# A change to a kernel

A Trainium2 kernel in raw Bass. Each change is traced through the code before it is run; then its result is given, and at the end why.

## The inputs

From the reference program:

~~~python
kernel_name = 'mk_prb_d1_jaxref_r8_92d24f'
~~~

The reference program's inputs, by name, type and shape:

~~~text
L0_attn_x: float32 [2, 1024, 128]
L0_attn_in_proj_w: float32 [4, 384, 128]
L0_attn_in_proj_b: float32 [4, 384]
L0_attn_out_proj_w: float32 [4, 128, 128]
L0_attn_out_proj_b: float32 [4, 128]
L0_attn_ffn1_w: float32 [4, 512, 128]
L0_attn_ffn1_b: float32 [4, 512]
L0_attn_ffn2_w: float32 [4, 128, 512]
L0_attn_ffn2_b: float32 [4, 128]
L0_attn_ln1_w: float32 [4, 128]
L0_attn_ln1_b: float32 [4, 128]
L0_attn_ln2_w: float32 [4, 128]
L0_attn_ln2_b: float32 [4, 128]
L0_attn_final_w: float32 [128]
L0_attn_final_b: float32 [128]
L0_ffn_router_w: float32 [128, 8]
L0_ffn_router_b: float32 [8]
L0_ffn_w1: float32 [8, 128, 512]
L0_ffn_b1: float32 [8, 512]
L0_ffn_w2: float32 [8, 512, 128]
L0_ffn_b2: float32 [8, 128]
~~~

## The kernel

This version passes the check below. Parts that the changes do not touch are left out, as marked.

~~~python
from contextlib import ExitStack
import concourse.bass as bass
from concourse import mybir
# ... lines 4 to 10 stand in the diff
ds = bass.ds
B, T, D, L, H, F, E = 2, 1024, 128, 4, 16, 512, 8
P = 128
HD = D // H
NT = B * T // P
# ... lines 16 to 18 left out
FT = F // P
ROWS = 64
EPS = 1e-5
QSCALE = float(HD) ** -0.5
TILES = 40
GROUP = 4
RANKS = 2 * NT
# ... lines 26 to 46 left out
CHUNKS = (("X", 0), ("X", 1), ("E", 0), ("E", 1))
# ... lines 48 to 78 left out
END = [((), k, c) for k, c in
       [("wo", 0), ("wo", 1), ("ln2", 0), ("ln2", 1)] + [("h", (k, f)) for k in (0, 1) for f in range(FT)]
       + [("y", 0), ("y", 1)]]
END_BANK = (0, 1, 2, 3, 4, 5, 6, 7, 0, 1, 2, 3, 4, 5)
END_AFTER = (0,) * 4 + (4,) * 8 + (12, 12)
def number(contents, kind, which):
    return [e[1:] for e in contents].index((kind, which))
# ... lines 86 to 95 left out
def gelus_before(b, f):
    if f is None:
        return 0
    return 1 + 7 * f if b == 1 else 5 + 7 * f
def group_of(k, b, f):
# ... lines 101 to 107 stand in the diff
        def sem(name):
            return ctx.enter_context(nc.semaphore(name))
        def dram(name, shape, dt=F32):
            return nc.dram_tensor(name, shape, dt, kind="Internal").ap()
        PS = ctx.enter_context(nc.psum_tensor("PS", [P, 8, 512], F32))
# ... lines 113 to 117 left out
        xs = dram("xs", [TILES * P, D])
        ys = dram("ys", [TILES * P, D])
        idf = sb("idf", [P, P])
        idb = sb("idb", [P, P], BF16)
        io8 = sb("io8", [P, E])
        mk1 = sb("mk1", [P, 2, P], BF16)
# ... lines 124 to 135 stand in the diff
        wR = sb("wR", [P, 2, D])
# ... lines 137 to 144 stand in the diff
        xin = sb("xin", [P, NT, D])
        xr = sb("xr", [P, NT, D])
        both = sb("both", [P, 2, NT, D])
        xe = both[:, 1, :, :]
        xc = sb("xc", [P, NT, D])
# ... lines 150 to 154 left out
        lg = sb("lg", [P, NT, E])
        v8 = sb("v8", [P, NT, E])
        i8 = sb("i8", [P, NT, E], U32)
        i8f = sb("i8f", [P, NT, E])
        gd = sb("gd", [P, NT])
        ge = sb("ge", [P, NT])
        g1 = sb("g1", [P, NT])
        g2 = sb("g2", [P, NT])
        eq = sb("eq", [P, E, RANKS])
        cum = sb("cum", [P, E, RANKS])
        lg3 = sb("lg3", [P, E, RANKS])[:, :, :]
        turns = sb("turns", [P, TILES, E])[:, :, :]
        ne = sb("ne", [P, E])
        te = sb("te", [P, E])
        ti = sb("ti", [P, E])
        off = sb("off", [P, E])
# ... lines 171 to 177 stand in the diff
        parts = sb("parts", [P, 3, 2, T], BF16)
        vsb = sb("vsb", [P, UN, TB, G * HD])
# ... lines 180 to 186 left out
        mrow = sb("mrow", [G * 3, 2, T], BF16)
        PR = sb("PR", [P, 4, 2, 512])
# ... lines 189 to 197 stand in the diff
        S = {n: sem(n) for n in names}
        c_ldl = [sem(f"c_ldl{i}") for i in range(2)]
# ... lines 200 to 212 left out
        kcov = kcon.bitcast(BF16)
        qcov = qcon.bitcast(BF16)
# ... lines 215 to 220 left out
        MISC = PS[:, 7, :]
        TURN = MISC.bitcast(BF16)[0:3 * G, 0:512]
        x0 = both[:, 0, :, :].rearrange("p t d -> p (t d)")
        xsv = xs.rearrange("(g t p) d -> g p t d", t=GROUP, p=P)
        ysv = ys.rearrange("(g t p) d -> g p t d", t=GROUP, p=P)
        def wait_apart(eng, semaphore, value):
            eng.wait_ge(semaphore, value)
            eng.sem_inc(passed, 1)
# ... lines 229 to 231 left out
        def _(sp):
            for h in range(2):
                sp.dma_start(xin[:, TB * h:TB * h + TB, :], xv[:, TB * h:TB * h + TB, :]).then_inc(S["c_x"], 16)
# ... lines 235 to 246 stand in the diff
                sp.dma_start(wA[:, :], cA[ds(q, 1), :, :].rearrange("l p n -> (l p) n")).then_inc(S["c_wA"], 16)
                sp.dma_start(wV[:, :], rA[ds(q, 1), 0, :].to_broadcast([P, D])).then_inc(S["c_wA"], 16)
# ... lines 249 to 262 stand in the diff
            weights_A(0)
            sp.wait_ge(S["c_const"], 16 * 13)
            sp.dma_start(xs.rearrange("(t p) d -> p t d", p=P), zero[:, :].unsqueeze(1).to_broadcast([P, TILES, D]))\
                .then_inc(S["c_zero"], 16)
            for b in range(B):
                for dst, src in ((kfill, kcov), (qfill, qcov)):
                    sp.dma_start(dst[b, :, 6:8, :], src).then_inc(S["c_con"], 16)
            sp.wait_ge(S["c_con"], 64)
# ... lines 271 to 275 left out
            def staging(m, row, c, parts_of):
                cols = slice(512 * c, 512 * c + 512)
                for part in parts_of:
                    wait_apart(sp, S[("s_hi", "s_mid", "s_lo")[part]], m + 1)
                    for s, dst in ((0, qfill), (1, kfill)):
                        for blocks in (Q_PARTS, K_PARTS)[s][part]:
                            n = len(range(8)[blocks])
                            sp.dma_start(dst[row, :, blocks, cols],
                                         parts[:, part, s, cols].unsqueeze(1).to_broadcast([P, n, 512]))\
                                .then_inc(c_stg[row][c], 16)
            def minus_max(n, par, half):
                wait_apart(sp, S["s_taken"], n + 1)
# ... lines 288 to 312 left out
            def reciprocals_in(f, row):
                wait_apart(sp, c_rec[row], 16 * f + 16)
                sp.dma_start(rT[:, row, :], orec[half_heads(row), :].unsqueeze(1).to_broadcast([H, HD, T]))\
# ... lines 316 to 318 left out
            def phase(p, b, f, q, base, contents):
# ... lines 320 to 322 left out
                for j in range(PH):
                    U, u, par = PH * p + j, PH * b + j, j % 2
                    minus_max(base + number(contents, "turn%d" % j, 1), par, 1)
                    if j == 0 and f is not None:
                        reciprocals_out(p, row)
                        if b == 1:
                            wait_apart(sp, S["s_taken"], base)
# ... lines 330 to 335 stand in the diff
                    outputs(u, U, 0)
# ... lines 337 to 349 stand in the diff
                        for half in range(2):
                            wait_apart(sp, S["s_s2"], 24 * U + (8, 24)[half])
                            if j == 2:
                                wait_apart(sp, c_stg[row][half], STG * (q + 1))
# ... lines 354 to 360 stand in the diff
            for c in range(2):
                staging(c, 0, c, (0, 1, 2))
# ... lines 363 to 366 left out
            minus_max(number(START, "turn0", 0), 0, 0)
            phase(0, 0, None, 0, len(START), FIRST_PLAN)
            with sp.Fori(0, L - 1, 1) as l:
                phase(2 * l + 1, 1, l, l + 1, odd_base(l), ODD_PLAN)
                phase(2 * l + 2, 0, l, l + 1, even_base(l), EVEN_PLAN)
            phase(7, 1, L - 1, None, odd_base(L - 1), LAST_PLAN)
            sums_in(8, L - 1, 1)
            reciprocals_out(8, 1)
            reciprocals_in(L - 1, 1)
            for row in range(B):
                for c in range(2):
                    sp.wait_ge(S["s_fin"], 3 * (2 * row + c) + 3)
                    sp.dma_start(ov[:, half_tiles(row, c), :], xc[:, half_tiles(row, c), :]).then_inc(S["c_out"], 16)
            sp.wait_ge(S["c_out"], 64)
        @block.gpsimd
        def _(pool):
            pool.memset(mhalf[:, :], -0.5).then_inc(S["s_ms"], 1)
            pool.memset(vbuf[:, :, :, :, :], 1.0).then_inc(S["s_ms"], 1)
            pool.memset(mx[:, :, :, :, :], -3.0e38).then_inc(S["s_ms"], 1)
            pool.wait_ge(S["s_ms"], 3)
# ... lines 387 to 399 left out
            def add_bias(which, idx, row, c, src=xr):
                pool.wait_ge(S["s_lnxc"], idx + 1)
                tiles = xr[:, half_tiles(row, c), :]
                pool.tensor_tensor(tiles, src[:, half_tiles(row, c), :], wR[:, which:which + 1, :].to_broadcast([P, 4, D]), ALU.add)\
# ... lines 404 to 407 left out
            def max_parts(U, par, half):
                n = 2 * U + half
                tiles = slice(4 * half, 4 * half + 4)
                wait_apart(pool, S["s_negm"], n + 1)
                pool.tensor_copy(mp[:, par, tiles, :, 0], negm[:, par, tiles, :]).then_inc(S["s_mpool"], 1)
                pool.wait_ge(S["s_mpool"], 4 * n + 1)
                pool.tensor_tensor(mres[:, par, tiles, :], negm[:, par, tiles, :], mp[:, par, tiles, :, 0],
                                   ALU.subtract).then_inc(S["s_mpool"], 1)
                wait_apart(pool, S["s_mpool"], 4 * n + 2)
                pool.tensor_copy(mp[:, par, tiles, :, 1], mres[:, par, tiles, :]).then_inc(S["s_mpool"], 1)
                pool.wait_ge(S["s_mpool"], 4 * n + 3)
                pool.tensor_tensor(mp[:, par, tiles, :, 2], mres[:, par, tiles, :], mp[:, par, tiles, :, 1],
                                   ALU.subtract).then_inc(S["s_mpool"], 1)
            def scatter(first, last):
# ... lines 422 to 427 stand in the diff
                                            in_offset=bass.IndirectOffsetOnAxis(ap=slot[:, k:k + 1], axis=0))\
                        .then_inc(S["c_both"], 16)
            def combine(row, c):
                tiles = half_tiles(row, c)
                n = 4 * (2 * row + c)
                for k, g in enumerate((g1, g2)):
                    pool.tensor_tensor(both[:, k, tiles, :], both[:, k, tiles, :],
                                       g[:, tiles].unsqueeze(2).to_broadcast([P, 4, D]), ALU.mult).then_inc(S["s_both"], 1)
                for k in range(2):
                    wait_apart(pool, S["s_both"], n + 2 + k)
                    pool.tensor_tensor(xin[:, tiles, :], xin[:, tiles, :], both[:, k, tiles, :], ALU.add)\
                        .then_inc(S["s_both"], 1)
            def phase(p, b, f, q, base, contents):
                row = 1 - b
                for j in range(PH):
# ... lines 443 to 447 left out
                    if j < 3 or q is not None:
                        if j == 3:
                            wait_apart(pool, S["s_taken"], base + number(contents, "v", 1) + 1)
                        wait_apart(pool, S["s_pv"], 12 * U + CR_PV)
# ... lines 452 to 465 stand in the diff
                        gather(16 * j, 16 * j + 16)
                    if q is None and j == 2:
                        wait_apart(pool, S["c_both"], 16 * RANKS)
                        for half in range(4):
                            combine(half // 2, half % 2)
# ... lines 471 to 477 stand in the diff
                        for c in range(2):
                            rstd_of(4 * p + 6 + c, c)
                            if q is not None:
                                if c == 0:
                                    wait_apart(pool, S["c_wA"], 48 * (q + 1))
# ... lines 483 to 495 left out
            pool.wait_ge(S["s_taken"], number(START, "v", 1) + 1)
            values(0, 0)
            pool.wait_ge(S["c_wA"], 48)
# ... lines 499 to 502 left out
            with pool.Fori(0, L - 1, 1) as l:
                phase(2 * l + 1, 1, l, l + 1, odd_base(l), ODD_PLAN)
                phase(2 * l + 2, 0, l, l + 1, even_base(l), EVEN_PLAN)
            phase(7, 1, L - 1, None, odd_base(L - 1), LAST_PLAN)
# ... lines 507 to 512 left out
        @block.scalar
        def _(act):
            act.sem_inc(S["s_exp"], CR_EXP)
# ... lines 516 to 522 stand in the diff
            def x0_out(k):
                act.wait_ge(S["s_lnT"], k + 1)
                act.activation(x0[:, 512 * k:512 * k + 512], PS[:, k, :], ACT.Copy).then_inc(S["s_lnev"], 1)
            def turn_out(n, U, par, half):
                act.wait_ge(S["s_full"], n + 1)
                act.activation(mrow[:, par, 512 * half:512 * half + 512], TURN, ACT.Copy).then_inc(S["s_taken"], 1)
            def h_out(n, k, f, b):
                act.wait_ge(S["s_full"], n + 1)
                act.activation(hb[:, HBUF[k], f, :], MISC, ACT.Identity, bias=wF[:, 2 * F + f:2 * F + f + 1])\
                    .then_inc(S["s_taken"], 1)
            def xt_out(n):
                act.wait_ge(S["s_full"], n + 1)
                act.activation(xGT[:, :], MISC, ACT.Copy).then_inc(S["s_taken"], 1)
            def gelu(chunk, taken):
                act.wait_ge(S["s_taken"], taken)
                act.activation(hb[:, HBUF[chunk], :, :], hb[:, HBUF[chunk], :, :], ACT.Gelu).then_inc(S["s_gelu"], 1)
            def split_hi(m, row, c, taken):
                cols = slice(512 * c, 512 * c + 512)
                act.wait_ge(S["s_taken"], taken)
# ... lines 542 to 554 left out
            def sums_out(U, qh):
# ... lines 556 to 558 left out
                act.activation(osb[:, qh, :], PS[:, 4, :], ACT.Copy).then_inc(S["s_oev"], 1)
# ... lines 560 to 602 left out
            act.wait_ge(S["s_gd"], 1)
            act.activation(ge[:, :], gd[:, :], ACT.Exp).then_inc(S["s_ge"], 1)
# ... lines 605 to 612 left out
            for c in range(2):
                n = number(END, "ln2", c)
                norm_out(base + n, 2, L - 1, 1, c, END_BANK[n])
            for k in (0, 1):
                gelu(k, base + number(END, "h", (k, 3)) + 1)
        @block.tensor
        def _(pe):
            pe.sem_inc(S["s_pv"], CR_PV)
            def taken(n):
                if not (isinstance(n, int) and n == 0):
                    pe.wait_ge(S["s_taken"], n)
            def turn(n, U, par, half):
                pe.wait_ge(S["s_mpool"], 4 * (2 * U + half) + 4)
                taken(n)
# ... lines 627 to 630 left out
            def norm_turn(n, idx, row, c, bank=7):
                pe.wait_ge(S["s_lnxc"], idx + 1)
                taken(n)
                for t in range(4):
# ... lines 635 to 661 stand in the diff
                        last = pe.matmul(PS[:, bank, P * j:P * j + P], hb[:, HBUF[k], m, P * j:P * j + P],
# ... lines 663 to 673 stand in the diff
                    last = pe.matmul(PS[:, bank, P * t:P * t + P], OT[:, row, P * (4 * c + t):P * (4 * c + t) + P],
                                     wB[:, 0:D], start=True, stop=True)
                last.then_inc(S["s_full"], 1)
            def project(n, s, q, row, c, bank=7):
                if s == 0:
                    wait_apart(pe, S["c_wA"], 48 * (q + 1))
                taken(n)
                if s < 2:
                    last = pe.matmul(PS[:, bank, :], wA[:, D * s:D * s + D], xnT[:, row, 512 * c:512 * c + 512],
                                     start=True, stop=True)
                else:
                    for t in range(4):
                        last = pe.matmul(PS[:, bank, P * t:P * t + P], xnT[:, row, P * (4 * c + t):P * (4 * c + t) + P],
                                         wA[:, 2 * D:3 * D], start=True, stop=True)
# ... lines 688 to 724 left out
            def p2_values(U, par, t):
# ... lines 726 to 731 left out
                for h in range(G):
                    last = pe.matmul(PS[32 * h:32 * h + 32, 4, q0 - 512 * qh:512], vbuf[:, par, kt, h, :],
# ... lines 734 to 736 left out
            def phase(p, b, f, q, base, contents):
                row = 1 - b
                g0 = gelus_before(b, f)
                done = chunks_of(b, f, q)
                for j in range(PH):
                    U, par, nth = PH * p + j, j % 2, 2 * p + j // 2
                    more = j < 3 or q is not None
                    for s in range(SLOTS):
# ... lines 745 to 747 left out
                        for n, (spots, kind, which) in enumerate(contents):
                            if (j, s) in spots:
                                if kind[:4] == "turn" and which == 1:
                                    turn(base + n, U, par, 1)
                                if kind[:4] == "turn" and which == 0:
                                    turn(base + n, U + 1, 1 - par, 0)
# ... lines 754 to 760 stand in the diff
                                    norm_turn(base + n, 4 * p + 4 + which, row, which)
                                if kind == "ln1":
                                    norm_turn(base + n, 4 * p + 6 + which, row, which)
                                if kind in ("q", "k", "v"):
                                    project(base + n, "qkv".index(kind), q, row, which)
# ... lines 766 to 772 stand in the diff
                            p2_values(U - 1, 1 - par, JOBN - 1)
                        if s % 2 == 1 and s >= 3:
                            p2_values(U, par, s // 2 - 1)
            pe.wait_ge(S["c_const"], 16 * 13)
            for n, (_, kind, c) in enumerate(START):
                if kind == "ln1":
                    norm_turn(START_AFTER[n], 2 + c, 0, c, START_BANK[n])
                if kind in ("q", "k", "v"):
                    project(START_AFTER[n], "qkv".index(kind), 0, 0, c, START_BANK[n])
            for k in range(4):
                pe.wait_ge(S["s_lnxc"], (1, 2, 5, 6)[k])
                for t in range(4):
                    last = pe.transpose(PS[:, k, P * t:P * t + P], xe[:, 4 * k + t, :], idf[:, :])
                last.then_inc(S["s_lnT"], 1)
            pe.wait_ge(S["s_lnev"], 4)
            for t in range(NT):
                last = pe.matmul(PS[:, 4, E * t:E * t + E], x0[:, P * t:P * t + P], rw[:, :], start=True, stop=True)
            last.then_inc(S["s_lgp"], 1)
            pe.wait_ge(S["s_taken"], 8)
            for k in range(P1N):
                p1_step(0, 0, 0, 0, k, first=True)
                if k == 8:
                    pe.wait_ge(S["s_g"], 3)
                    pe.matmul(PS[:, 0, 0:E * RANKS], tri[:, :], eq[:, :, :].rearrange("p e k -> p (e k)"), start=True, stop=True)
                    pe.matmul(PS[:, 1, 0:E * RANKS], ones[:, 0:P], eq[:, :, :].rearrange("p e k -> p (e k)"),
                              start=True, stop=True).then_inc(S["s_rank"], 1)
                if k == 20:
                    turn(number(START, "turn0", 0), 0, 0, 0)
            pe.wait_ge(S["s_route"], 1)
            phase(0, 0, None, 0, len(START), FIRST_PLAN)
            with pe.Fori(0, L - 1, 1) as l:
                phase(2 * l + 1, 1, l, l + 1, odd_base(l), ODD_PLAN)
                phase(2 * l + 2, 0, l, l + 1, even_base(l), EVEN_PLAN)
            phase(7, 1, L - 1, None, odd_base(L - 1), LAST_PLAN)
            p2_values(L * UN - 1, 1, JOBN - 1)
            base = odd_base(L - 1) + len(LAST_PLAN)
            for n, (_, kind, which) in enumerate(END):
                after, bank = base + END_AFTER[n], END_BANK[n]
                if n == 0:
                    pe.wait_ge(S["s_oev"], 2 * L * UN + CR_OEV)
                    pe.wait_ge(S["s_p1m"], L * UN * P1N)
                if kind == "wo":
                    attention_out(after, 14 + which, L - 1, 1, which, bank)
# ... lines 816 to 825 stand in the diff
                dve.sem_inc(c_o[qh], ODMA)
                dve.sem_inc(c_od[qh], 16)
# ... lines 828 to 836 left out
            def ln_var(idx, c):
                dve.wait_ge(S["s_lnag"], idx + 1)
                dve.tensor_scalar(ve[:, c, :], mv[:, c, :, 1], EPS, None, ALU.add).then_inc(S["s_lnve"], 1)
# ... lines 840 to 843 left out
            def ln_apply(idx, row, c, src, dst, tiles=(0, 1, 2, 3)):
                if tiles[0] == 0:
                    dve.wait_ge(S["s_lnrs"], idx + 1)
                for t in tiles:
                    tile = TB * row + 4 * c + t
                    last = dve.tensor_scalar(dst[:, tile, :], src[:, tile, :], mv[:, c, t, 0:1],
                                             rstd[:, c, t:t + 1], ALU.subtract, ALU.mult)
                if tiles[-1] == 3:
                    last.then_inc(S["s_lnxc"], 1)
            def h_out(n, k, f, b, bank):
                dve.wait_ge(S["s_full"], n + 1)
                if CHUNKS[k][0] == "X":
                    dve.tensor_scalar(hb[:, HBUF[k], f, :], PS[:, bank, :], wF[:, 2 * F + f:2 * F + f + 1], None, ALU.add)\
                        .then_inc(S["s_taken"], 1)
# ... lines 858 to 871 stand in the diff
                    tiles = xr[:, half_tiles(row, c), :]
                    last = dve.tensor_tensor(tiles, PS[:, bank, :].rearrange("p (t d) -> p t d", t=4), tiles, ALU.add)
                last.then_inc(S["s_taken"], 1)
            def wo_out(n, biases, row, c, bank):
                wait_apart(dve, S["s_bias"], biases)
                dve.wait_ge(S["s_full"], n + 1)
                tiles = xr[:, half_tiles(row, c), :]
                dve.tensor_tensor(tiles, PS[:, bank, :].rearrange("p (t d) -> p t d", t=4), tiles, ALU.add)\
                    .then_inc(S["s_taken"], 1)
            def qk_out(n, s, row, c, bank):
                dve.wait_ge(S["s_full"], n + 1)
                dve.tensor_scalar(x32[:, row, s, 512 * c:512 * c + 512], PS[:, bank, :], wA[:, 3 * D + 2 + s:3 * D + 3 + s],
                                  QSCALE if s == 0 else 1.0, ALU.add, ALU.mult).then_inc(S["s_taken"], 1)
            def v_out(n, row, c, bank):
                dve.wait_ge(S["s_full"], n + 1)
                dve.tensor_tensor(vsb[:, 4 * row:4 * row + 4, 4 * c:4 * c + 4, :].rearrange("p g k e -> p k g e"),
                                  PS[:, bank, :].rearrange("p (k g e) -> p k g e", k=4, g=4),
                                  wV[:, :].rearrange("p (o g e) -> p o g e", o=1, g=4).to_broadcast([P, 4, 4, G * HD]),
                                  ALU.add).then_inc(S["s_taken"], 1)
            def out_of_bank(n, kind, which, g, biases, b, row, bank=7):
# ... lines 892 to 909 left out
            def final(row, c, idx):
                dve.wait_ge(S["s_lnxc"], idx + 1)
                o = xc[:, half_tiles(row, c), :]
                dve.wait_ge(S["s_both"], 4 * (2 * row + c) + 4)
# ... lines 914 to 918 left out
            def maximum(U, par, k):
# ... lines 920 to 924 left out
                if k == P1L - 1 or k == P1N - 1:
                    tiles = slice(0, 4) if k == P1L - 1 else slice(4, 8)
# ... lines 927 to 929 left out
            def ln_step(idx, row, c, first, now, ready, src=xr):
                (j, k), (j0, s0) = now, first
                if (j, k) == (j0, 2 * s0 + 1):
                    if ready is not None:
                        wait_apart(dve, S["s_taken"], ready)
# ... lines 935 to 970 left out
            dve.wait_ge(S["c_x"], 16 * 2)
# ... lines 972 to 984 left out
            for c in range(2):
                ln_apply(4 + c, 1, c, xin, xe)
# ... lines 987 to 993 stand in the diff
            last.then_inc(S["s_v8"], 1)
            dve.wait_ge(S["s_v8"], 1)
            dve.tensor_tensor(gd[:, :], v8[:, :, 1], v8[:, :, 0], ALU.subtract).then_inc(S["s_gd"], 1)
            for t in range(NT):
                last = dve.max_index(i8[:, t, :], v8[:, t, :], lg[:, t, :])
            last.then_inc(S["s_i8"], 1)
            dve.wait_ge(S["s_i8"], 1)
            dve.tensor_copy(i8f[:, :, :], i8[:, :, :]).then_inc(S["s_g"], 1)
            dve.wait_ge(S["s_g"], 1)
            for k in range(2):
                dve.tensor_tensor(eq[:, :, NT * k:NT * k + NT], io8[:, :].unsqueeze(2).to_broadcast([P, E, NT]),
                                  i8f[:, :, k].unsqueeze(1).to_broadcast([P, E, NT]), ALU.is_equal).then_inc(S["s_g"], 1)
            dve.wait_ge(S["s_ge"], 1)
            dve.tensor_scalar(gd[:, :], ge[:, :], 1.0, None, ALU.add).then_inc(S["s_g"], 1)
            dve.wait_ge(S["s_g"], 4)
            dve.reciprocal(g1[:, :], gd[:, :]).then_inc(S["s_g"], 1)
            dve.wait_ge(S["s_g"], 5)
            dve.tensor_tensor(g2[:, :], ge[:, :], g1[:, :], ALU.mult).then_inc(S["s_g"], 1)
            before_rank = PS[:, 0, 0:E * RANKS].rearrange("p (e k) -> p e k", e=E)
            totals = PS[:, 1, 0:E * RANKS].rearrange("p (e k) -> p e k", e=E)
            def routing(step):
                if step == 0:
                    dve.wait_ge(S["s_rank"], 1)
                    dve.tensor_tensor_scan(cum[:, :, :].rearrange("p e k -> p (e k)"), ones[:, :], PS[:, 1, 0:E * RANKS], 0.0,
                                           ALU.mult, ALU.add).then_inc(S["s_g"], 1)
                    dve.tensor_reduce(ne[:, :], totals, AXX, ALU.add).then_inc(S["s_g"], 1)
                    dve.wait_ge(S["s_g"], 8)
                    dve.tensor_tensor(lg3, ne[:, :].unsqueeze(2).to_broadcast([P, E, RANKS]),
                                      bound[:, :].unsqueeze(1).to_broadcast([P, E, RANKS]), ALU.is_gt).then_inc(S["s_g"], 1)
                    dve.wait_ge(S["s_g"], 9)
                    dve.tensor_reduce(te[:, :], lg3, AXX, ALU.add).then_inc(S["s_g"], 1)
                    dve.wait_ge(S["s_g"], 10)
                    dve.tensor_tensor_scan(ti[:, :], ones[:, 0:E], te[:, :], 0.0, ALU.mult, ALU.add).then_inc(S["s_g"], 1)
                    dve.wait_ge(S["s_g"], 11)
                    dve.tensor_tensor(te[:, :], ti[:, :], te[:, :], ALU.subtract).then_inc(S["s_g"], 1)
                    dve.wait_ge(S["s_g"], 12)
                    dve.scalar_tensor_tensor(out=off[:, :], in0=te[:, :], scalar=float(P), in1=ne[:, :],
                                             op0=ALU.mult, op1=ALU.add).then_inc(S["s_g"], 1)
                    dve.wait_ge(S["s_g"], 13)
                    dve.tensor_tensor(off[:, :], off[:, :], cum[:, :, RANKS - 1], ALU.subtract).then_inc(S["s_g"], 1)
                if step == 1:
                    dve.tensor_tensor(cum[:, :, :], cum[:, :, :], totals, ALU.subtract).then_inc(S["s_g"], 1)
                    dve.wait_ge(S["s_g"], 15)
                    dve.tensor_tensor(cum[:, :, :], cum[:, :, :], before_rank, ALU.add).then_inc(S["s_g"], 1)
                    dve.wait_ge(S["s_g"], 16)
                    dve.tensor_tensor(cum[:, :, :], cum[:, :, :], off[:, :].unsqueeze(2).to_broadcast([P, E, RANKS]),
                                      ALU.add).then_inc(S["s_g"], 1)
                if step == 2:
                    dve.wait_ge(S["s_g"], 17)
                    dve.tensor_tensor(cum[:, :, :], cum[:, :, :], eq[:, :, :], ALU.mult).then_inc(S["s_g"], 1)
                    dve.wait_ge(S["s_g"], 18)
                    dve.tensor_reduce(slotf[:, :], cum[:, :, :].rearrange("p e k -> p k e"), AXX, ALU.add).then_inc(S["s_g"], 1)
                    dve.wait_ge(S["s_g"], 19)
# ... lines 1047 to 1057 stand in the diff
                if k in (10, 16, 22, 28):
                    routing((k - 10) // 6)
            phase(0, 0, None, 0, len(START), FIRST_PLAN)
            with dve.Fori(0, L - 1, 1) as l:
                phase(2 * l + 1, 1, l, l + 1, odd_base(l), ODD_PLAN)
                phase(2 * l + 2, 0, l, l + 1, even_base(l), EVEN_PLAN)
            phase(7, 1, L - 1, None, odd_base(L - 1), LAST_PLAN)
            base = odd_base(L - 1) + len(LAST_PLAN)
            for n, (_, kind, which) in enumerate(END):
                if (kind, which) == ("wo", 0):
                    reciprocals(L - 1, 1)
                    for c in range(2):
                        normalise(L - 1, 1, c)
                out_of_bank(base + n, kind, which, 0, 4 * 7 + 2, 1, 1, END_BANK[n])
                if (kind, which) == ("wo", 1):
                    for c in range(2):
                        dve.wait_ge(S["s_taken"], base + number(END, "wo", c) + 1)
# ... lines 1075 to 1077 left out
            for c in range(2):
                dve.wait_ge(S["s_taken"], base + number(END, "y", c) + 1)
# ... lines 1080 to 1083 left out
def bf16_bits(a):
    import numpy as np
    w = np.ascontiguousarray(a, np.float32).view(np.uint32).astype(np.uint64)
    return ((w + 0x7FFF + ((w >> 16) & 1)) >> 16).astype(np.uint16)
def bf16_parts(a, n=3):
    import numpy as np
    out = []
    r = np.asarray(a, np.float64)
    for _ in range(n):
        bits = bf16_bits(r)
        out.append(bits)
        r = r - (bits.astype(np.uint32) << 16).view(np.float32).astype(np.float64)
    return out
def constants():
    import numpy as np
    one = bf16_bits(1.0)
    pos = np.arange(P)
    m1 = np.where((pos % ROWS)[:, None, None] + ROWS * np.arange(2)[None, :, None] > pos[None, None, :], -1.0e30, 0.0)
# ... lines 1102 to 1108 stand in the diff
    for h in range(H):
        pos = slopes[h].astype(np.float64) * np.arange(T)
        for i, part in enumerate(bf16_parts(pos)):
            kcon[h, i, 0] = part
        for i, part in enumerate(bf16_parts(-pos)):
            qcon[h, i, 1] = part
        qcon[h, 0:3, 0] = one
        kcon[h, 0:3, 1] = one
        kcon[h, 3:6, 1] = one
    return dict(ident=np.eye(P, dtype=np.float32), identb=bf16_bits(np.eye(P)),
                iota=np.tile(np.arange(E, dtype=np.float32), (P, 1)),
                m1=bf16_bits(m1), m2=bf16_bits(m2), route=route,
                kcon=kcon.reshape(H * 8, 2, T), qcon=qcon.reshape(H * 8, 2, T))
def kernel(**inputs):
    import numpy as _np
# ... lines 1124 to 1126 left out
    a = {k.replace("L0_attn_", "a_").replace("L0_ffn_", "m_"): _np.asarray(v) for k, v in inputs.items()}
    cat = _np.concatenate
    def col(v):
        return v[..., None]
    def tiles(w):
        n = w.shape[0]
        return w.reshape(n, FT, P, D).transpose(0, 2, 1, 3).reshape(n, P, FT * D)
    bi = a["a_in_proj_b"]
    layout = dict(
        x=a["a_x"],
        cA=cat([a["a_in_proj_w"].transpose(0, 2, 1), col(a["a_ln1_w"]), col(a["a_ln1_b"]),
                col(bi[:, 0:D]), col(bi[:, D:2 * D])], axis=2),
        rA=_np.stack([bi[:, 2 * D:], a["a_out_proj_b"], a["a_ffn2_b"]], axis=1),
# ... lines 1140 to 1148 stand in the diff
    nc = _bacc.Bacc("TRN2", target_bir_lowering=False, num_devices=1)
    arrays, args = {}, {}
    for name, v in layout.items():
        v = _np.ascontiguousarray(v)
        arrays[f"in_{name}"] = v
        args[name] = nc.dram_tensor(f"in_{name}", v.shape, _mybir.dt.from_np(v.dtype), kind="ExternalInput").ap()
    args["out"] = nc.dram_tensor("out_0", (B, T, D), _mybir.dt.float32, kind="ExternalOutput").ap()
    build(nc, **args)
    r = _run(nc, [arrays], core_ids=[0])
    return r.results[0]["out_0"]
~~~

## The check

Each version is built for the chip and then run in the instruction-level simulator with its race detector on. The run must end, and the outputs must be finite and agree with the reference within bounds. A version can fail by a data race, a semaphore race, a deadlock, NaN or inf, wrong values, a read of memory that it has not written, or a refusal by the build. The simulator fills memory that was never written with NaN and refuses most reads of bytes that still belong to an earlier tile. The race detector takes semaphore waits and drains, with what follows from them, as order. Queue order serves between TensorE's matmuls and transposes, except in the row-tile case below; on another engine it does not order a compute instruction's write after an earlier compute instruction's read, whatever the distance. It also counts as data races, when nothing orders them, two engines on one PSUM bank and 32-partition quadrant, reads included; two matmuls from different row tiles of one tiling mode into one bank and quadrant; and two Pool instructions in which different Q7 cores both read or both write the same 16 partitions, the cores being counted from each operand's start partition. A wait on an engine's compute instruction covers its earlier compute instructions. Most reads of SBUF or PSUM bytes last written under another tensor's name are refused, padding included.

## Change 1, to the kernel above

~~~diff
--- before.py
+++ after.py
@@ -4,7 +4,6 @@
 F32 = mybir.dt.float32
 BF16 = mybir.dt.bfloat16
 U32 = mybir.dt.uint32
-I32 = mybir.dt.int32
 ALU = mybir.AluOpType
 ACT = mybir.ActivationFunctionType
 AXX = mybir.AxisListType.X
@@ -101,7 +100,7 @@
     if f is None:
         return 0
     return 3 * f + k - 1 if b == 1 else 3 * f + 3
-def build(nc, x, cA, rA, cB, moe, router_w, rb_b2, fin, ident, identb, iota, m1, m2, route, kcon, qcon, out):
+def build(nc, x, cA, rA, cB, moe1, moe2, router_w, rb, fin, ident, identb, iota, m1, m2, route, kcon, qcon, out):
     with ExitStack() as ctx:
         def sb(name, shape, dt=F32):
             return ctx.enter_context(nc.sbuf_tensor(name, shape, dt))
@@ -124,12 +123,12 @@
         mk2 = sb("mk2", [P, 2, P], BF16)
         mhalf = sb("mhalf", [P, 4])
         rw = sb("rw", [P, E])
-        rb = sb("rb", [P, E])
+        rbb = sb("rbb", [P, E])
         tri = sb("tri", [P, P])
         ones = sb("ones", [P, 2 * P])
         zero = sb("zero", [P, P])
         bound = sb("bound", [P, RANKS])
-        place = sb("place", [P, TILES])
+        place = sb("place", [P, TILES + 1])
         finw = sb("finw", [P, 2, D])
         wA = sb("wA", [P, 3 * D + 4])
         wV = sb("wV", [P, D])
@@ -137,8 +136,8 @@
         wB = sb("wB", [P, D + 2])
         NW = 2 * F + FT
         wF = sb("wF", [P, NW])
-        wG = sb("wG", [P, GROUP, NW])
-        bG = sb("bG", [P, GROUP, D])
+        w1G = sb("w1G", [P, GROUP, F + FT])
+        w2G = sb("w2G", [P, GROUP, F + D])
         xG = sb("xG", [P, GROUP, D])
         xGT = sb("xGT", [P, GROUP * P])
         yG = sb("yG", [P, GROUP, D])
@@ -171,7 +170,8 @@
         slotf = sb("slotf", [P, RANKS])
         slot = sb("slot", [P, RANKS], U32)
         home = sb("home", [P, TILES])
-        expert_of = sb("expert_of", [P, TILES], I32)
+        wrow = sb("wrow", [P, TILES], U32)
+        wsel = sb("wsel", [P, GROUP], U32)
         x32 = sb("x32", [P, B, 2, T])
         OT = x32[:, :, 0, :]
         rT = x32[:, :, 1, :]
@@ -189,9 +189,9 @@
         osb = sb("osb", [P, 2, 512])
         den = sb("den", [P, 2, P])
         hb = sb("hb", [P, 2, FT, 512])
-        names = """c_const c_x c_wA c_wB c_con c_out
+        names = """c_const c_x c_wA c_wB c_wF c_con c_out
             s_lnst s_lnag s_lnve s_lnrs s_lnxc s_lnT s_lnev
-            s_ms s_lgp s_lg s_v8 s_i8 s_gd s_ge s_g s_rank s_route c_zero c_xs c_g c_ys c_both s_both
+            s_ms s_lgp s_lg s_v8 s_i8 s_gd s_ge s_g s_rank s_route c_zero c_xs s_sel c_gx c_g1 c_g2 c_ys c_both s_both
             s_hi s_r s_mid s_lo s_bias s_full s_taken s_gelu
             s_p1 s_p1m s_negm s_mpool s_vb
             s_s2 s_exp s_pv s_oev s_rc s_onT s_fin""".split()
@@ -235,12 +235,12 @@
             for dst, src in ((idf[:, :], ident), (idb[:, :], identb.bitcast(BF16)), (io8[:, :], iota), (mk1[:, :, :], m1.bitcast(BF16)),
                              (mk2[:, :, :], m2.bitcast(BF16)),
                              (rw[:, :], router_w),
-                             (rb[:, :], rb_b2[0:1, 0:E].to_broadcast([P, E])),
+                             (rbb[:, :], rb[:].unsqueeze(0).to_broadcast([P, E])),
                              (tri[:, :], route[:, 0:P]),
                              (ones[:, :], route[:, P:3 * P]),
                              (zero[:, :], route[:, 3 * P:4 * P]),
                              (bound[:, :], route[:, 4 * P:4 * P + RANKS]),
-                             (place[:, :], route[:, 4 * P + RANKS:4 * P + RANKS + TILES]),
+                             (place[:, :], route[:, 4 * P + RANKS:4 * P + RANKS + TILES + 1]),
                              (finw[:, :, :], fin.unsqueeze(0).to_broadcast([P, 2, D]))):
                 sp.dma_start(dst, src).then_inc(S["c_const"], 16)
             def weights_A(q):
@@ -249,14 +249,11 @@
                 sp.dma_start(wR[:, 0, :], rA[ds(q, 1), 1, :].to_broadcast([P, D])).then_inc(S["c_wA"], 16)
             def weights_B(f):
                 sp.dma_start(wB[:, :], cB[ds(f, 1), :, NW:].rearrange("l p n -> (l p) n")).then_inc(S["c_wB"], 16)
-                sp.dma_start(wF[:, :], cB[ds(f, 1), :, 0:NW].rearrange("l p n -> (l p) n")).then_inc(S["c_wB"], 16)
                 sp.dma_start(wR[:, 1, :], rA[ds(f, 1), 2, :].to_broadcast([P, D])).then_inc(S["c_wB"], 16)
-            def group_in(g):
-                for i in range(GROUP):
-                    e = sp.value_load(expert_of[0:1, ds(GROUP * g + i, 1)], min_val=0, max_val=E - 1)
-                    sp.dma_start(wG[:, i, :], moe[ds(e, 1), :, :].rearrange("l p n -> (l p) n")).then_inc(S["c_g"], 16)
-                    sp.dma_start(bG[:, i, :], rb_b2[ds(e + 1, 1), :].to_broadcast([P, D])).then_inc(S["c_g"], 16)
-                sp.dma_start(xG[:, :, :], xsv[ds(g, 1), :, :, :].rearrange("g p t d -> (g p) t d")).then_inc(S["c_g"], 16)
+            def weights_F(f):
+                sp.dma_start(wF[:, :], cB[ds(f, 1), :, 0:NW].rearrange("l p n -> (l p) n")).then_inc(S["c_wF"], 16)
+            def rows_in(g):
+                sp.dma_start(xG[:, :, :], xsv[ds(g, 1), :, :, :].rearrange("g p t d -> (g p) t d")).then_inc(S["c_gx"], 16)
             def group_out(g, taken):
                 wait_apart(sp, S["s_taken"], taken)
                 sp.dma_start(ysv[ds(g, 1), :, :, :].rearrange("g p t d -> (g p) t d"), yG[:, :, :]).then_inc(S["c_ys"], 16)
@@ -330,6 +327,8 @@
                             wait_apart(sp, S["s_bias"], 4 * p)
                             weights_B(f)
                         reciprocals_in(f, row)
+                        if b == 1:
+                            weights_F(f)
                     if j == 2 and q is not None:
                         staging(2 * p + 2, row, 0, (0, 1, 2))
                         staging(2 * p + 3, row, 1, (0, 1, 2))
@@ -337,13 +336,12 @@
                     if j == 0 and q is not None:
                         if f is not None:
                             wait_apart(sp, S["s_taken"], base)
-                            group_in(group_of(2 if b == 1 else 3, b, f))
+                            rows_in(group_of(2 if b == 1 else 3, b, f))
                         if b == 1:
                             weights_A(q)
                     if j == 2 and f is None:
-                        wait_apart(sp, S["s_route"], 1)
                         wait_apart(sp, S["c_xs"], 16 * RANKS)
-                        group_in(0)
+                        rows_in(0)
                     if j < 3 or q is not None:
                         minus_max(base + number(contents, "turn%d" % j, 0), 1 - par, 0)
                     if j < 2 or q is not None:
@@ -354,7 +352,7 @@
                             load((u + 2) % UN, par, (j + 2) % 4, half)
                             if half == 0 and j == 2 and f is not None and b == 1:
                                 group_out(group_of(2, b, f), base + number(contents, "y", 2) + 1)
-                                group_in(group_of(3, b, f))
+                                rows_in(group_of(3, b, f))
                             if half == 0 and j == 3:
                                 group_out(group_of(3, b, f), base + number(contents, "y", 3) + 1)
                     outputs(u, U, 1)
@@ -422,6 +420,22 @@
                 for k in range(first, last):
                     pool.indirect_dma_start(out=xs[:, :], out_offset=bass.IndirectOffsetOnAxis(ap=slot[:, k:k + 1], axis=0),
                                             in_=xe[:, k % NT, :], in_offset=None).then_inc(S["c_xs"], 16)
+            def weights_1(g, taken):
+                if taken is not None:
+                    wait_apart(pool, S["s_taken"], taken)
+                pool.tensor_copy(wsel[:, :], wrow[:, ds(GROUP * g, GROUP)]).then_inc(S["s_sel"], 1)
+                wait_apart(pool, S["s_sel"], g + 1)
+                for i in range(GROUP):
+                    pool.indirect_dma_start(out=w1G[:, i, :], out_offset=None, in_=moe1[:, :],
+                                            in_offset=bass.IndirectOffsetOnAxis(ap=wsel[:, i:i + 1], axis=0))\
+                        .then_inc(S["c_g1"], 16)
+            def weights_2(g, taken):
+                if taken is not None:
+                    wait_apart(pool, S["s_taken"], taken)
+                for i in range(GROUP):
+                    pool.indirect_dma_start(out=w2G[:, i, :], out_offset=None, in_=moe2[:, :],
+                                            in_offset=bass.IndirectOffsetOnAxis(ap=wsel[:, i:i + 1], axis=0))\
+                        .then_inc(S["c_g2"], 16)
             def gather(first, last):
                 for k in range(first, last):
                     pool.indirect_dma_start(out=both[:, k // NT, k % NT, :], out_offset=None, in_=ys[:, :],
@@ -452,14 +466,25 @@
                         values((PH * b + j + 1) % UN, 1 - par)
                     if j == 2 and q is not None:
                         split_lo(2 * p + 3, row, 1)
+                    if j == 0 and f is not None and q is not None:
+                        g = group_of(2 if b == 1 else 3, b, f)
+                        weights_1(g, base)
+                        weights_2(g, None)
+                    if j == 3 and b == 1 and q is not None:
+                        weights_2(group_of(3, b, f), base + number(contents, "y", 2) + 1)
                     if j == 0 and f is None:
                         wait_apart(pool, S["s_route"], 1)
                         wait_apart(pool, S["c_zero"], 16)
                         scatter(0, 8)
                     if j < 3 or q is not None:
                         max_parts(U + 1, 1 - par, 0)
+                    if j == 2 and b == 1 and q is not None:
+                        weights_1(group_of(3, b, f), base + number(contents, "h", (2, 3)) + 1)
                     if j == 0 and f is None:
                         scatter(8, 16)
+                    if j == 2 and f is None:
+                        weights_1(0, None)
+                        weights_2(0, None)
                     if q is None and j == 0:
                         wait_apart(pool, S["c_ys"], 16 * (TILES // GROUP))
                     if q is None and j < 2:
@@ -471,7 +496,7 @@
                     if j == 0 and f is not None:
                         for c in range(2):
                             rstd_of(4 * p + 4 + c, c)
-                        wait_apart(pool, S["c_wB"], 48 * (f + 1))
+                        wait_apart(pool, S["c_wB"], 32 * (f + 1))
                         for c in range(2):
                             add_bias(1, 4 * p + 4 + c, row, c)
                     if j == 1:
@@ -516,7 +541,7 @@
             act.sem_inc(S["s_oev"], CR_OEV)
             def norm_out(n, which, layer, row, c, bank=7):
                 w, at, loaded = ((wA, 3 * D, S["c_wA"]), (wB, D, S["c_wB"]))[which - 1]
-                wait_apart(act, loaded, 48 * (layer + 1))
+                wait_apart(act, loaded, (48, 32)[which - 1] * (layer + 1))
                 act.wait_ge(S["s_full"], n + 1)
                 act.activation(xnT[:, row, 512 * c:512 * c + 512], PS[:, bank, :], ACT.Identity, scale=w[:, at:at + 1],
                                bias=w[:, at + 1:at + 2]).then_inc(S["s_taken"], 1)
@@ -635,27 +660,31 @@
                     last = pe.transpose(PS[:, bank, P * t:P * t + P], xc[:, TB * row + 4 * c + t, :], idf[:, :])
                 last.then_inc(S["s_full"], 1)
             def group_turn(n, g):
-                wait_apart(pe, S["c_g"], 16 * (2 * GROUP + 1) * (g + 1))
+                wait_apart(pe, S["c_gx"], 16 * g + 16)
                 taken(n)
                 for t in range(GROUP):
                     last = pe.transpose(MISC[:, P * t:P * t + P], xG[:, t, :], idf[:, :])
                 last.then_inc(S["s_full"], 1)
-            def h_piece(n, k, i, f, row, bank=7):
+            def h_piece(n, k, i, g, f, row, bank=7):
                 what, c = CHUNKS[k]
                 if what == "X" and f == 0:
-                    wait_apart(pe, S["c_wB"], 48 * (i + 1))
+                    wait_apart(pe, S["c_wF"], 16 * (i + 1))
+                if what == "E" and f == 0:
+                    wait_apart(pe, S["c_g1"], 16 * GROUP * (g + 1))
                 taken(n)
                 if what == "X":
                     last = pe.matmul(PS[:, bank, :], wF[:, P * f:P * f + P], xnT[:, row, 512 * c:512 * c + 512],
                                      start=True, stop=True)
                 else:
                     for m in range(FT):
-                        last = pe.matmul(PS[:, bank, P * m:P * m + P], wG[:, f, P * m:P * m + P], xGT[:, P * f:P * f + P],
+                        last = pe.matmul(PS[:, bank, P * m:P * m + P], w1G[:, f, P * m:P * m + P], xGT[:, P * f:P * f + P],
                                          start=True, stop=True)
                 last.then_inc(S["s_full"], 1)
-            def y_piece(n, k, g, j, bank=7):
+            def y_piece(n, k, gelus, g, j, bank=7):
                 if j == 0:
-                    wait_apart(pe, S["s_gelu"], g + 1)
+                    wait_apart(pe, S["s_gelu"], gelus + 1)
+                    if CHUNKS[k][0] == "E":
+                        wait_apart(pe, S["c_g2"], 16 * GROUP * (g + 1))
                     taken(n)
                 for m in range(FT):
                     if CHUNKS[k][0] == "X":
@@ -663,11 +692,11 @@
                                          wF[:, F + P * m:F + P * m + P], start=(m == 0), stop=(m == FT - 1))
                     else:
                         last = pe.matmul(PS[:, bank, P * j:P * j + P], hb[:, HBUF[k], j, P * m:P * m + P],
-                                         wG[:, j, F + P * m:F + P * m + P], start=(m == 0), stop=(m == FT - 1))
+                                         w2G[:, j, P * m:P * m + P], start=(m == 0), stop=(m == FT - 1))
                 if j == 3:
                     last.then_inc(S["s_full"], 1)
             def attention_out(n, m, f, row, c, bank=7):
-                wait_apart(pe, S["c_wB"], 48 * (f + 1))
+                wait_apart(pe, S["c_wB"], 32 * (f + 1))
                 pe.wait_ge(S["s_onT"], m + 1)
                 taken(n)
                 for t in range(4):
@@ -754,7 +783,7 @@
                                 if kind == "xt":
                                     group_turn(base + n, group_of(which, b, f))
                                 if kind == "h":
-                                    h_piece(base + n, which[0], f, which[1], row)
+                                    h_piece(base + n, which[0], f, group_of(which[0], b, f), which[1], row)
                                 if kind == "wo":
                                     attention_out(base + n, 2 * p - 2 + which, f, row, which)
                                 if kind == "ln2":
@@ -766,7 +795,7 @@
                                 if kind == "y":
                                     for t in range(4):
                                         if spots[t] == (j, s):
-                                            y_piece(base + n, which, g0 + done.index(which), t)
+                                            y_piece(base + n, which, g0 + done.index(which), group_of(which, b, f), t)
                         if more and STEP_AT[2 * s + 1] is not None:
                             p1_step(U + 1, 1 - par, (j + 1) % 4, nth + par, STEP_AT[2 * s + 1])
                         if s == 0 and not (f is None and j == 0):
@@ -816,10 +845,10 @@
                 if kind == "ln2":
                     norm_turn(after, 36 + which, 1, which, bank)
                 if kind == "h":
-                    h_piece(after, which[0], L - 1, which[1], 1, bank)
+                    h_piece(after, which[0], L - 1, 0, which[1], 1, bank)
                 if kind == "y":
                     for j in range(4):
-                        y_piece(after, which, gelus_before(1, L - 1) + 2 + which, j, bank)
+                        y_piece(after, which, gelus_before(1, L - 1) + 2 + which, 0, j, bank)
         @block.vector
         def _(dve):
             for qh in range(2):
@@ -858,14 +887,14 @@
                 else:
                     dve.tensor_tensor(hb[:, HBUF[k], f, :].rearrange("p (m n) -> p m n", m=FT),
                                       PS[:, bank, :].rearrange("p (m n) -> p m n", m=FT),
-                                      wG[:, f, 2 * F:2 * F + FT].unsqueeze(2).to_broadcast([P, FT, P]), ALU.add)\
+                                      w1G[:, f, F:F + FT].unsqueeze(2).to_broadcast([P, FT, P]), ALU.add)\
                         .then_inc(S["s_taken"], 1)
             def y_out(n, k, g, biases, row, bank):
                 what, c = CHUNKS[k]
                 if what == "E":
                     wait_apart(dve, S["c_ys"], 16 * g)
                     dve.wait_ge(S["s_full"], n + 1)
-                    last = dve.tensor_tensor(yG[:, :, :], PS[:, bank, :].rearrange("p (t d) -> p t d", t=4), bG[:, :, :], ALU.add)
+                    last = dve.tensor_tensor(yG[:, :, :], PS[:, bank, :].rearrange("p (t d) -> p t d", t=4), w2G[:, :, F:F + D], ALU.add)
                 else:
                     wait_apart(dve, S["s_bias"], biases + c + 1)
                     dve.wait_ge(S["s_full"], n + 1)
@@ -987,7 +1016,7 @@
             dve.wait_ge(S["c_const"], 16 * 13)
             dve.wait_ge(S["s_lgp"], 1)
             dve.tensor_tensor(lg[:, :, :], PS[:, 4, 0:NT * E].rearrange("p (t e) -> p t e", e=E),
-                              rb[:, :].unsqueeze(1).to_broadcast([P, NT, E]), ALU.add).then_inc(S["s_lg"], 1)
+                              rbb[:, :].unsqueeze(1).to_broadcast([P, NT, E]), ALU.add).then_inc(S["s_lg"], 1)
             dve.wait_ge(S["s_lg"], 1)
             for t in range(NT):
                 last = dve.max(v8[:, t, :], lg[:, t, :])
@@ -1047,11 +1076,13 @@
                     dve.tensor_copy(slot[:, :], slotf[:, :]).then_inc(S["s_g"], 1)
                 if step == 3:
                     dve.tensor_tensor(turns, ti[:, :].unsqueeze(1).to_broadcast([P, TILES, E]),
-                                      place[:, :].unsqueeze(2).to_broadcast([P, TILES, E]), ALU.is_le).then_inc(S["s_g"], 1)
+                                      place[:, 0:TILES].unsqueeze(2).to_broadcast([P, TILES, E]), ALU.is_le).then_inc(S["s_g"], 1)
                     dve.wait_ge(S["s_g"], 21)
                     dve.tensor_reduce(home[:, :], turns, AXX, ALU.add).then_inc(S["s_g"], 1)
                     dve.wait_ge(S["s_g"], 22)
-                    dve.tensor_scalar(expert_of[:, :], home[:, :], float(E - 1), None, ALU.min).then_inc(S["s_route"], 1)
+                    dve.tensor_scalar(home[:, :], home[:, :], float(E - 1), float(P), ALU.min, ALU.mult).then_inc(S["s_g"], 1)
+                    dve.wait_ge(S["s_g"], 23)
+                    dve.tensor_scalar(wrow[:, :], home[:, :], place[:, TILES:TILES + 1], None, ALU.add).then_inc(S["s_route"], 1)
             dve.wait_ge(S["s_ms"], 3)
             for k in range(P1N):
                 maximum(0, 0, k)
@@ -1102,7 +1133,7 @@
     m2 = np.where(pos[None, None, :] > (pos % ROWS)[:, None, None] + ROWS * np.arange(2)[None, :, None], -1.0e30, 0.0)
     pos = np.arange(P)
     route = np.concatenate([np.where(pos[:, None] < pos[None, :], 1.0, 0.0), np.ones((P, 2 * P)), np.zeros((P, P)),
-                            np.tile(P * np.arange(RANKS), (P, 1)), np.tile(np.arange(TILES), (P, 1))], axis=1).astype(np.float32)
+                            np.tile(P * np.arange(RANKS), (P, 1)), np.tile(np.arange(TILES), (P, 1)), pos[:, None]], axis=1).astype(np.float32)
     kcon = np.zeros((H, 8, 2, T), np.uint16)
     qcon = np.zeros((H, 8, 2, T), np.uint16)
     slopes = (2.0 ** (-0.5 * np.arange(1, H + 1))).astype(np.float32)
@@ -1140,9 +1171,10 @@
         cB=cat([a["a_ffn1_w"].transpose(0, 2, 1), tiles(a["a_ffn2_w"].transpose(0, 2, 1)),
                 a["a_ffn1_b"].reshape(L, FT, P).transpose(0, 2, 1),
                 a["a_out_proj_w"].transpose(0, 2, 1), col(a["a_ln2_w"]), col(a["a_ln2_b"])], axis=2),
-        moe=cat([a["m_w1"], tiles(a["m_w2"]), a["m_b1"].reshape(E, FT, P).transpose(0, 2, 1)], axis=2),
+        moe1=cat([a["m_w1"], a["m_b1"].reshape(E, FT, P).transpose(0, 2, 1)], axis=2).reshape(E * P, F + FT),
+        moe2=cat([tiles(a["m_w2"]), _np.repeat(a["m_b2"][:, None], P, 1)], axis=2).reshape(E * P, F + D),
         router_w=a["m_router_w"],
-        rb_b2=cat([_np.pad(a["m_router_b"], (0, D - E))[None], a["m_b2"]], axis=0),
+        rb=a["m_router_b"],
         fin=_np.stack([a["a_final_w"], a["a_final_b"]]),
     )
     layout.update(constants())
~~~

### Trace

1. Hunks in order.
- `I32` goes; `build` takes `moe1, moe2, rb`.
- `rb` becomes tile `rbb`; `place` gains a column.
- `wG`/`bG` become `w1G` [P,4,516] and `w2G` [P,4,640].
- `expert_of` becomes `wrow` (U32), and `wsel` [P,4] is new.
- Semaphores: `c_wF`, `s_sel`, `c_gx`, `c_g1`, `c_g2` arrive; `c_g` leaves.
- SP: `weights_B` is two DMAs, `weights_F` is separate, `group_in` shrinks to `rows_in`, and one `s_route` wait goes.
- Pool: `weights_1`/`weights_2` gather expert weights by indirect DMA, at four places in `phase`.
- Waits on `c_wB` become 32 per layer.
- PE: new waits in `group_turn`, `h_piece`, `y_piece`, with a new `g` argument.
- DVE: biases come from `w1G`/`w2G`; routing step 3 gains an instruction.
- Host: `route`, `moe1`, `moe2`, `rb`.

2. Space: `wG`+`bG` was 16448+2048 = 18496 bytes per partition; `w1G`+`w2G` is 8256+10240 = 18496. `place` adds 4 bytes and `wsel` 16. The full total cannot be formed from the print, and the growth is tiny. Net semaphores rise by four.

3. Constants. The SP list is idf, idb, io8, mk1, mk2, rw, rbb, tri, ones, zero, bound, place, finw: 13, matching `16 * 13`. `route` ends with `pos[:, None]`, so the slice of width TILES+1 is in bounds, and `place[p, 40] = p`. `rb` is [8], broadcast to [P,8].

4. Index arithmetic. `s_g` is 22 after the `home` reduction. The added `tensor_scalar` waits 22, writes `min(home,7)*128`, and makes 23; the next waits 23 and writes `wrow = home + p` as U32. The largest value is 7*128+127 = 1023, exact in fp32 and in range of 1024 rows. The scalar `place[:, TILES:TILES+1]` is an fp32 [P,1] operand. The same-engine read after write on `home` has its semaphore wait, which the Trainium skill's Vector page demands.

5. Layout. `moe1` is [E,128,512] joined with [E,128,4] and reshaped to [1024,516]; row e*128+p is partition p of expert e. `w1G[:, f, P*m:...]` and `w1G[:, f, F:F+FT]` pick the same columns as before. `moe2` is [E,128,512] from `tiles` plus b2 repeated over partitions, 640 wide; `w2G[:, j, P*m:...]` and `w2G[:, :, F:F+D]` ([P,4,128]) match `yG`. Each gather writes all 516 or 640 columns on 128 partitions, so no byte read is unwritten.

6. `c_wB`: two DMAs per layer give 32*(f+1). Changed waiters are `add_bias`'s caller, `norm_out` (`(48, 32)[which - 1]`) and `attention_out`. `c_wF`: one DMA per layer, first at phase 1 with f=0 giving 16, last at phase 7 with f=3 giving 64; `h_piece` waits 16*(i+1). In END, i is L-1, so 64. ACT and DVE read `wF` biases only after `s_full`, which PE posts after that wait.

7. Is `wF` overwritten too early? `weights_F` runs on SP after `wait_apart(sp, S["s_taken"], base)` for b==1, which covers every X `h` and `y` of the earlier phases. Later placement only delays it. The wait on `c_rec` in front belongs to the same row's normalisation, which precedes ln2 and h, so no cycle arises there.

8. Group numbers. Phase 0 uses 0; odd phases 3f+1 and 3f+2; even phases 3f+3; with f=0..2 that is groups 0..9. `c_gx` gets one DMA per group: 16 for group 0, 160 for group 9, as `16 * g + 16` asks. `c_g1` and `c_g2` get 64 per group and are waited at 64*(g+1). `s_sel` reaches g+1. Phase 7 has q None and issues none.

9. Can increments of two groups mix on `c_g1`? Group 1 is issued after `s_taken >= base`, group 2 after h(2,3) is taken, group 3 after the next base. Each implies that PE saw the earlier group's full count in its `f == 0` wait. `c_g2` follows likewise through y. The mixed completion counting that the DMA page warns about does not occur.

10. Overwriting `w1G`: group 2 waits `number(contents, "h", (2, 3)) + 1`. The PE reads end before `s_full`, and the DVE bias read ends before `s_taken`. `w2G` for group 2 waits y(2) taken, and `y_out` reads its bias before that increment. `xG` for group 2 follows y(2) through `group_out`.

11. `rows_in(0)` lost its `s_route` wait; it reads only `xs`, under `c_xs`. `wrow` is read on Pool, which waited `s_route` at j==0 of phase 0. That suspicion has nothing left.

12. `wsel` is a single buffer. `tensor_copy` writes it, `wait_apart(pool, S["s_sel"], g + 1)` orders the gathers after it. Is the next copy ordered after the earlier gathers' index reads? For 0→1 and 2→3, `base` implies y taken, so both counts were seen. For 1→2 the copy at j==2 waits h(2,3), which implies `c_g1` of group 1 but not `c_g2`; the `weights_2(group 1)` gathers also read `wsel`.

13. Between them, on Pool, stand `max_parts` at j==0 and later, with `pool.wait_ge(S["s_mpool"], 4 * n + 1)` on Pool instructions issued after those gathers. By the Trainium skill's DMA page, on SWDGE the Q7 cores compute the descriptors, so the index read belongs to Pool's own descriptor generation. A wait on a later Pool instruction then covers it. If the index read were instead held until the DMA completes, only y(2) would order it. A `max_parts` wait on `s_negm` might also carry y(2) through DVE order, but the plan positions are left out. This stays open as a possible race.

14. Cycles. Phase 1 Pool at j==0 waits `base` after its `values`; phase 0 contents need no Pool work behind that point. At j==2 Pool waits h(2,3); SP at j==2, half 0, already waits y(2), so that content lies in this stretch. At j==3 Pool waits y(2), earlier than y(3), which consumes the data. In phase 0, `weights_1(0)` follows the half-0 maxima of unit 3; the spots of FIRST_PLAN are left out, though xt for group 0 depended on SP's j==2 already. No cycle is shown.

15. Operand legality: `pool.tensor_copy` is SBUF to SBUF, U32, starting at partition 0. The indirect DMAs have the form of `gather`, [P,1] U32 offsets into a DRAM row table, from GpSimd. No new PSUM access is made by Pool.

16. Weighing: values, counts and buffer reuse close. The riskiest new access is the rewrite of `wsel` for group 3f+2 while group 3f+1's second gathers may be outstanding; it closes through the `s_mpool` waits if the index read is Pool's. The forecast is a pass, with a data race on `wsel` as the main alternative.

Verdict before the run: it passes the check (chance of passing: 66 in 100).

### Result

The version failed with a data race.

~~~text
RaceCondition: Single-core race (core 0)
WRITE(wsel) without proper synchronization with prior op READ(wsel) that updates c_g2 to 80, but this WRITE only waited on c_g2 >= 64.
Prior Instruction I-1453 :  PL DMACopy out=[dt.float32@w2G_set:[[2560, 128], [1, 640]]] in=[dt.float32@in_moe2_set:[[640, 1024], [1, 640]], dt.uint32@wsel_set:[[4, 128], [1, 1]], R[Pool_last_index_1451]] queue=qPoolDynamic mode=Copy oob_is_err=True cce_op=AluOpType.bypass single_packet=False ant_dge_precooked=False  update:S[c_g2]+=16
Current Instruction I-1643 :  PL TensorCopy out=[dt.uint32@wsel_set:[[4, 128], [1, 4]]] in=[dt.uint32@wrow_set:R[Pool_tmp_1648][[40, 128], [1, 4]]]  update:S[s_sel]++1
~~~

## Trying a fix

Step 12 names this fault: `c_g2` to 80 is group 1's first `weights_2` gather, and the `wsel` write is group 2's `tensor_copy` with only group 0's 64 known. Step 13's later Pool waits do not cover a DMA's read; its completion count, `16 * GROUP * g`, must be awaited.

~~~diff
--- before.py
+++ after.py
@@ -424,4 +424,5 @@
                 if taken is not None:
                     wait_apart(pool, S["s_taken"], taken)
+                    wait_apart(pool, S["c_g2"], 16 * GROUP * g)
                 pool.tensor_copy(wsel[:, :], wrow[:, ds(GROUP * g, GROUP)]).then_inc(S["s_sel"], 1)
                 wait_apart(pool, S["s_sel"], g + 1)
~~~

Before group g's copy, `c_g2` must reach 64 * g: 128 for group 2, which is all four gathers of group 1. Those gathers were issued earlier on Pool, so the wait makes no cycle. Group 0 passes `None` and skips it. The `c_g1` readers stay ordered through h taken by then. No space or semaphore is added. The remaining risk is a second fault hidden behind the first, in the new weight or row buffers, or in left-out plan positions. Chance of passing: 84 in 100.

The patched version passed the check.

The run confirms that with the `c_g2` wait no race on `wsel` is left and that no deadlock follows; it was not run on a chip. The patch cures the fault. It gives up an overlap: group 2's copy and `w1G` gathers, and Pool's work behind them, now wait until group 1's `w2G` loads have landed. A second `wsel` buffer for groups 3f+2 would likely avoid that; no run tested it.

## Why change 1 failed

The deciding rule comes from the message: an indirect DMA's index read ends with that DMA's own completion increment, and later Pool compute instructions do not end it.

PE's wait for the h pieces is on `c_g1`, so their being taken proves the `w1G` loads only. The matching wait on `c_g2` stands in `y_piece`, which comes later. Before the change no DMA read an index tile for the expert weights: SP took each expert by `value_load` from `expert_of`, which the routing wrote once.

Harm on a chip is unclear. The Trainium skill's DMA page has Q7 cores compute the descriptors, so the index may be read well before the data lands.

The trace in hindsight. Step 12 had the exact pair: "implies `c_g1` of group 1 but not `c_g2`". Step 13 argued against it, though it left it "open as a possible race", by taking it that the index read belongs to Pool's instruction stream, so that `pool.wait_ge(S["s_mpool"], 4 * n + 1)` on a later Pool instruction would cover it. The check's line "A wait on an engine's compute instruction covers its earlier compute instructions" does not reach that read.

The gather's only completion signal is `.then_inc(S["c_g2"], 16)`, and the check's text counts order from semaphore waits. The DMA page likewise gives the completion semaphore as the order that an author has. Asking which wait on `c_g2` reaches 128 before the copy shows none in the failing version; the patched version puts one there.

Step 13 did add that otherwise "only y(2) would order it", and its suggestion that `s_negm` might carry y(2) was left unproved. Step 16 nevertheless forecast a pass. Step 11, which closes `wrow` and `rows_in(0)`, stands, as do the group counts of step 8.

To carry over. When an index tile read by indirect DMAs is rewritten, check that the rewrite is ordered after the completion count of every DMA that read it. A wait that proves only that one set's data was used does not cover another set issued after it, and the completion of a later compute instruction on the issuing engine does not by itself cover either.
